# A change to a kernel

A Trainium2 kernel in raw Bass. Each change is traced through the code before it is run; then its result is given, and at the end why.

## The kernel

This version passes the check below. Parts that the changes do not touch are left out, as marked.

~~~python
from contextlib import ExitStack
import concourse.bass as bass
from concourse import mybir
P = 128
ALU = mybir.AluOpType
ACT = mybir.ActivationFunctionType
F32 = mybir.dt.float32
F32R = mybir.dt.float32r
I32 = mybir.dt.int32
BF16 = mybir.dt.bfloat16
AX_X = mybir.AxisListType.X
EPS = 1e-5
TILES = 4
BLK = TILES * P
def first(n):
    return isinstance(n, int) and n == 0
def attention(nc, x, ctxT, g_xattn, Wq, Wk, Wv, Wo, bo, x1_dram, xn2_dram):
    B, Nq, D = x.shape
    DC, KEYS = ctxT.shape[1:]
# ... lines 20 to 23 left out
    NC = D // P
    KP = DC // 2
    PK = 2 * KEYS
    NB = B * Nq // BLK
    KA = (PK - P) // 2
    CH = [(0, KA), (KA, P), (KA + P, KA)]
    MID = KEYS - KA
    assert MID == DH and PAIRS == 8 and NC == 2 and Nq == 2 * BLK
    with ExitStack() as ctx:
        def sb(name, shape, dt=F32):
            return ctx.enter_context(nc.sbuf_tensor(name, shape, dt))
        def sem(name):
            return ctx.enter_context(nc.semaphore(name))
        wq = [sb(f"wq_{s}", [P, NC, INNER], F32R) for s in ("hi", "lo")]
        wk = [sb(f"wk_{s}", [KP, 2, INNER], F32R) for s in ("hi", "lo")]
        wv = [sb(f"wv_{s}", [KP, 2, INNER], F32R) for s in ("hi", "lo")]
        wo = [sb(f"wo_{s}", [P, PAIRS, D], F32R) for s in ("hi", "lo")]
        cx = [sb(f"cx_{s}", [KP, 2, KEYS + P], F32R) for s in ("hi", "lo")]
        cx_raw = sb("cx_raw", [KP, 2, KEYS + P])
        kst = [sb(f"kst_{s}", [P, PAIRS, PK], F32R) for s in ("hi", "lo")]
        VW = 3 * DH + P
        vst = [sb(f"vst_{s}", [P, PAIRS, VW], F32R) for s in ("hi", "lo")]
        qT = [sb(f"qT_{s}", [P, 4, BLK], F32R) for s in ("hi", "lo")]
        prob = sb("prob", [P, 3, TILES, PK])
        pT = [sb(f"pT_{s}", [P, 3, BLK], F32R) for s in ("hi", "lo")]
        oT = [sb(f"oT_{s}", [P, PAIRS, BLK], F32R) for s in ("hi", "lo")]
        xw = sb("xw", [P, 3, TILES, D])
        xn = xw[:, 2]
        xT = [sb(f"xT_{s}", [P, NC, BLK], F32R) for s in ("hi", "lo")]
        ident = sb("ident", [P, P])
        tbo = sb("tbo", [P, D])
# ... lines 55 to 62 left out
        ps = ctx.enter_context(nc.psum_tensor("ps", [P, 8, 512], F32))
# ... lines 64 to 66 left out
        stage0 = prob[:, :].rearrange("p a t k -> p (a t k)")[:, 0:NC * INNER]
        stage1 = xw[:, 1:3].rearrange("p a t c -> p (a t c)")
        half = xw[:, 1].rearrange("p t c -> p (t c)")
        WEIGHTS = [(Wk, wk, KP, 2, stage0), (Wv, wv, KP, 2, stage1), (Wq, wq, P, NC, stage0)]
# ... lines 71 to 73 left out
        w_in = [sem(f"w{i}_in") for i in range(5)]
        ident0 = sem("ident0"); ident_done = sem("ident_done"); zeroed = sem("zeroed")
        w_hi = sem("w_hi"); w_lo = sem("w_lo")
        gate_in = sem("gate_in"); tg_done = sem("tg_done"); tbo_done = sem("tbo_done")
        cx_in = sem("cx_in"); cx_hi = sem("cx_hi"); cx_lo = sem("cx_lo")
        kv_done = sem("kv_done"); kv_hi = sem("kv_hi"); kv_lo = sem("kv_lo")
        x_in = sem("x_in"); ln1 = sem("ln1"); xn_done = sem("xn_done"); xb_done = sem("xb_done")
        xt_done = sem("xt_done"); xt_hi = sem("xt_hi"); xt_lo = sem("xt_lo")
        q_done = sem("q_done"); q_hi = sem("q_hi"); q_lo = sem("q_lo")
        s_done = sem("s_done"); max_done = sem("max_done"); exp_done = sem("exp_done")
        rden_done = sem("rden_done"); p_done = sem("p_done")
        t_done = sem("t_done"); pt_hi = sem("pt_hi"); pt_lo = sem("pt_lo")
        pv_done = sem("pv_done"); o_hi = sem("o_hi"); o_lo = sem("o_lo")
        wo_done = sem("wo_done"); x1_done = sem("x1_done"); ln2 = sem("ln2"); xn2_done = sem("xn2_done")
        x1_out = sem("x1_out"); xn2_out = sem("xn2_out")
        chain = sem("chain"); pool_go = sem("pool_go"); dve_go = sem("dve_go")
# ... lines 90 to 95 left out
        def _(sp):
            def load_ctx(b):
                sp.wait_ge(cx_lo, b + 1)
                sp.dma_start(cx_raw[:, :, 0:KEYS], cxb[b]).then_inc(cx_in, 16)
                sp.dma_start(cx_raw[:, :, KEYS:KEYS + MID], cxb[b, :, :, KA:KEYS]).then_inc(cx_in, 16)
                sp.dma_start(cx_raw[:, :, KEYS + MID:KEYS + P], cxb[b, :, :, 0:MID]).then_inc(cx_in, 16)
            def load_weight(i):
                w, _, p, m, stage = WEIGHTS[i]
# ... lines 104 to 111 stand in the diff
            load_weight(1)
            for i, before in ((2, 1), (3, 2), (4, 4)):
                sp.wait_ge(w_lo, before)
                load_weight(i)
            sp.wait_ge(w_lo, 5)
# ... lines 117 to 134 left out
        def _(pool):
# ... lines 136 to 138 left out
            pool.memset(ident[:, :], 0.0).then_inc(ident0, 1)
            pool.wait_ge(ident0, 1)
            pool.affine_select(out=ident[:, :], in_=ident[:, :], compare_op=ALU.not_equal, fill=1.0,
# ... lines 142 to 145 left out
            def apply_ln1(n, k):
# ... lines 147 to 149 left out
                for t in range(TILES):
                    pool.tensor_scalar(xn[:, t, :], xw[:, k, t, :], sc[0][:, 3, t:t + 1], sc[0][:, 4, t:t + 1],
                                       ALU.mult, ALU.add).then_inc(xn_done, 1)
            def add_bias(n, k):
                pool.wait_ge(xn_done, 4 * n + 5)
                pool.tensor_tensor(xw[:, k], xw[:, k], tbo[:, :].unsqueeze(1).broadcast_to([P, TILES, D]),
                                   ALU.add).then_inc(xb_done, 1)
            def apply_ln2(n, k, last):
# ... lines 158 to 161 left out
                for t in range(TILES):
                    i = pool.tensor_scalar(xn[:, t, :], xw[:, k, t, :], sc[1][:, 3, t:t + 1], sc[1][:, 4, t:t + 1],
                                           ALU.mult, ALU.add)
                i.then_inc(xn2_done, 1)
            def normalise(n, p):
                pool.wait_ge(rden_done, 8 * n + p + 1)
                pool.tensor_tensor(prob[:, p % 3].rearrange("p t (h k) -> p (t h) k", h=2),
                                   prob[:, p % 3].rearrange("p t (h k) -> p (t h) k", h=2),
                                   rden[:, p % 3].rearrange("p t h -> p (t h)").unsqueeze(2)
                                   .broadcast_to([P, 2 * TILES, KEYS]), ALU.mult).then_inc(p_done, 1)
# ... lines 172 to 195 left out
        def _(act):
            act.sem_inc(exp_done, 4)
            def weight_high(i):
                _, w, p, m, stage = WEIGHTS[i]
                act.wait_ge(w_in[i], 16)
                act.copy(w[0][:, :, :].rearrange("p k n -> p (k n)"), stage[0:p]).then_inc(w_hi, 1)
            def xt_high(n, c):
                act.wait_ge(xt_done, 2 * n + c + 1)
                act.copy(xT[0][:, c, :], ps[:, BQ, :]).then_inc(xt_hi, 1)
            def q_high(n, p):
                act.wait_ge(q_done, 8 * n + p + 1)
                act.copy(qT[0][:, p % 4, :], ps[:, BQ, :]).then_inc(q_hi, 1)
# ... lines 208 to 216 left out
            def pt_high(n, p, c):
                act.wait_ge(t_done, 3 * (8 * n + p) + c + 5)
                act.copy(pT[0][0:CH[c][1], c, :], ps[0:CH[c][1], BT + (3 * p + c) % 2, :]).then_inc(pt_hi, 1)
            def o_high(n, p):
                act.wait_ge(pv_done, 8 * n + p + 1)
                act.copy(oT[0][:, p, :], ps[:, BV, :]).then_inc(o_hi, 1)
            def cx_high(b):
                act.wait_ge(kv_done, 8 * b + 1)
                act.wait_ge(cx_in, 48 * b + 48)
                act.copy(cx[0][:, :, :], cx_raw[:, :, :]).then_inc(cx_hi, 1)
# ... lines 227 to 233 left out
            def v_high(b, j):
                r, c = V_PARTS[j]
                act.wait_ge(kv_done, 8 * b + j + 6)
                act.copy(vst[0][r, :, c], ps[r, BT + j, :].rearrange("p (a d) -> p a d", d=DH)).then_inc(kv_hi, 1)
            def step(n, b, k, p, last):
                change = k == 1 and not last
                ahead = (n, p + 2) if p < 6 else (n + 1, 0) if p == 7 and not last else None
                if p < 7:
                    exps(n, p + 1, 3)
                pt_high(n, p, 0)
                if p == 6 and not last:
                    xt_high(n + 1, 1)
                if ahead:
# ... lines 247 to 256 stand in the diff
                if p == 6 and change:
                    k_high(b + 1, 1)
                if p < 4:
                    q_high(n, p + 4)
                if p > 5 and not last:
                    q_high(n + 1, p - 6)
                pt_high(n, p, 2)
                if ahead:
                    exps(*ahead, 2)
                if p == 5 and not last:
                    xt_high(n + 1, 0)
                if p == 4 and change:
                    cx_high(b + 1)
                if p == 6 and change:
                    k_high(b + 1, 2)
                    k_high(b + 1, 3)
            def blk(n, b, k, last):
                for p in range(2, PAIRS):
                    step(n, b, k, p, last)
# ... lines 276 to 282 left out
                exps(n + 1, 1, 1)
                q_high(n + 1, 3)
                exps(n + 1, 1, 2)
                if k == 1:
                    for j in range(4):
# ... lines 288 to 295 stand in the diff
            act.wait_ge(zeroed, 4)
            for j in range(4):
                k_high(0, j)
            weight_high(2)
            xt_high(0, 0)
# ... lines 301 to 310 left out
            weight_high(3)
            step(0, 0, 0, 0, False)
            weight_high(4)
            step(0, 0, 0, 1, False)
# ... lines 315 to 320 left out
        def _(dve):
            def low(out, src, hi, done):
                dve.tensor_tensor(out, src, hi.bitcast(F32), ALU.subtract).then_inc(done, 1)
# ... lines 324 to 326 left out
            def weight_low(i):
                _, w, p, m, stage = WEIGHTS[i]
                dve.wait_ge(w_hi, i + 1)
                low(w[1][:, :, :].rearrange("p k n -> p (k n)"), stage[0:p],
                    w[0][:, :, :].rearrange("p k n -> p (k n)"), w_lo)
# ... lines 332 to 334 left out
            def scale_link(which, base, i, done):
# ... lines 336 to 342 left out
                elif i == 1:
                    r = dve.tensor_scalar(s[:, 0, :], v, EPS, None, ALU.add)
                elif i == 2:
                    r = dve.tensor_scalar(s[:, 1, :].bitcast(I32), s[:, 0, :].bitcast(I32), -0.5, float(0x5f3759df),
                                          ALU.mult, ALU.add)
                elif i == LINKS - 1:
                    r = dve.scalar_tensor_tensor(s[:, 4, :], m, -1.0, s[:, 3, :], ALU.mult, ALU.mult)
                elif kind == 0:
                    r = dve.tensor_tensor(s[:, 2, :], s[:, 1, :], s[:, 1, :], ALU.mult)
                elif kind == 1:
                    r = dve.scalar_tensor_tensor(s[:, 2, :], s[:, 2, :], -0.5, s[:, 0, :], ALU.mult, ALU.mult)
                else:
                    out = s[:, 1 if step_ < NEWTON - 1 else 3, :]
                    r = dve.scalar_tensor_tensor(out, s[:, 2, :], 1.5, s[:, 1, :], ALU.add, ALU.mult)
                r.then_inc(done if i == LINKS - 1 else chain, 1)
# ... lines 358 to 378 left out
            def xt_low(n, c):
                dve.wait_ge(xt_hi, 2 * n + c + 1)
                low(xT[1][:, c, :], ps[:, BQ, :], xT[0][:, c, :], xt_lo)
# ... lines 382 to 385 left out
            def recip(n, p):
                dve.wait_ge(exp_done, 4 * (8 * n + p) + 8)
                dve.reciprocal(rden[:, p % 3], den[:, p % 3]).then_inc(rden_done, 1)
# ... lines 389 to 398 left out
            def k_low(b, j):
                dve.wait_ge(kv_hi, 8 * b + j + 1)
                for h in range(2):
                    r = slice(h * DH, (h + 1) * DH)
                    part = kst[0][r, 2 * j:2 * j + 2, h * KEYS:(h + 1) * KEYS]
                    i = dve.scalar_tensor_tensor(kst[1][r, 2 * j:2 * j + 2, h * KEYS:(h + 1) * KEYS],
                                                 ps[r, j, 0:PK].rearrange("p (a k) -> p a k", a=2),
                                                 SCALE, part.bitcast(F32), ALU.mult, ALU.subtract)
# ... lines 407 to 411 left out
            def residual(n, k, t):
# ... lines 413 to 415 left out
                dve.scalar_tensor_tensor(xw[:, k, t, :], ps[:, BT + t, 0:D], tg[:, 0:1], xw[:, k, t, :],
                                         ALU.mult, ALU.add).then_inc(x1_done, 1)
            def step(n, b, k, p, last):
                change = k == 1 and not last
                ahead = (n, p + 2) if p < 6 else (n + 1, 0) if p == 7 and not last else None
                def between(t):
# ... lines 422 to 428 left out
                    if p == 4 and not last and t == 0:
                        x_stats(n + 1, 1 - k, 2)
                        x_stats(n + 1, 1 - k, 3)
                    if p == 4 and not last and t > 0:
                        for i in range((t - 1) * LINKS // 4, t * LINKS // 4):
# ... lines 434 to 454 stand in the diff
                    maxima(*ahead, 2)
                if p == 6 and change:
                    k_low(b + 1, 1)
                if p < 4:
                    q_low(n, p + 4)
# ... lines 460 to 473 left out
            def blk(n, b, k, last):
                for p in range(2, PAIRS):
                    step(n, b, k, p, last)
# ... lines 477 to 488 left out
                recip(n + 1, 0)
# ... lines 490 to 497 left out
                maxima(n + 1, 1, 3)
                residual(n, k, 3)
                if k == 1:
                    for j in range(4):
# ... lines 502 to 509 stand in the diff
                x_link(0, i)
            dve.sem_inc(chain, STAT)
            dve.wait_ge(tg_done, 1)
            dve.tensor_scalar(tbo[:, :], tbo[:, :], tg[:, 0:1], None, ALU.mult).then_inc(tbo_done, 1)
            weight_low(1)
# ... lines 515 to 517 left out
            weight_low(2)
# ... lines 519 to 522 left out
            for p in range(4):
                q_low(0, p)
                if p == 2:
                    recip(0, 0)
# ... lines 527 to 530 left out
            weight_low(3)
            step(0, 0, 0, 0, False)
            weight_low(4)
            step(0, 0, 0, 1, False)
# ... lines 535 to 540 left out
        def _(pe):
            def mm3(out, parts, first, last):
                n = 3 * len(parts)
                i = 0
                for a, b in parts:
                    for u, v in ((a[0], b[0]), (a[0], b[1]), (a[1], b[0])):
                        r = pe.matmul(out, u, v, start=first and i == 0, stop=last and i == n - 1)
                        i += 1
                return r
# ... lines 550 to 552 left out
            def transposes(n, c):
# ... lines 554 to 557 left out
                else:
                    pe.wait_ge(xt_lo, 2 * n + 1)
                for t in range(TILES):
                    i = pe.transpose(ps[:, BQ, t * P:(t + 1) * P], xn[:, t, c * P:(c + 1) * P], ident[:, :])
                i.then_inc(xt_done, 1)
            def project_q(n, b, k, p):
                if p == 0:
                    pe.wait_ge(xt_lo, 2 * n + 2)
# ... lines 566 to 571 left out
                mm3(ps[:, BQ, :], [(cut(wq, ALLP, c, slice(p * P, (p + 1) * P)), cut(xT, ALLP, c, ALLP))
                                   for c in range(NC)], True, True).then_inc(q_done, 1)
            def scores(n, b, k, p, t):
# ... lines 575 to 579 left out
                mm3(ps[:, t, 0:PK], [(cut(qT, ALLP, p % 4, slice(t * P, (t + 1) * P)), cut(kst, ALLP, p, ALLP))],
                    True, True).then_inc(s_done, 1)
            def transpose_p(n, b, k, p, c):
                c0, m = CH[c]
# ... lines 584 to 590 left out
                for t in range(TILES):
                    i = pe.transpose(ps[0:m, BT + (3 * p + c) % 2, t * P:(t + 1) * P],
                                     prob[:, p % 3, t, c0:c0 + m], ident[:, :])
                i.then_inc(t_done, 1)
            def values(n, b, k, p, c):
# ... lines 596 to 604 left out
                i = mm3(ps[:, BV, :], [(cut(vst, slice(0, m), p, cols), cut(pT, slice(0, m), c, ALLP))],
# ... lines 606 to 608 left out
            def out_proj(n, t, last):
                if t == 2 and not last:
                    pe.wait_ge(q_lo, 8 * n + 12)
                for p in range(PAIRS):
                    if t == 0 and p >= PAIRS - 2:
                        pe.wait_ge(o_lo, 8 * n + p + 2)
                    i = mm3(ps[:, BT + t, 0:D], [(cut(oT, ALLP, p, slice(t * P, (t + 1) * P)), cut(wo, ALLP, p, ALLP))],
                            p == 0, p == PAIRS - 1)
                i.then_inc(wo_done, 1)
            def project_k(b, j, n):
# ... lines 619 to 622 left out
                for a in range(2):
                    p = 2 * j + a
                    i = mm3(ps[:, j, a * KEYS:(a + 1) * KEYS],
# ... lines 626 to 628 left out
            def project_v(b, j, n):
# ... lines 630 to 635 left out
                mm3(ps[0:m, BT + j, :].rearrange("p (a d) -> p a d", d=DH),
                    [(cut(cx, ALLP, c, s), rhs[c]) for c in range(2)], True, True).then_inc(kv_done, 1)
            def step(n, b, k, p, last):
                change = k == 1 and not last
                here, nxt = (n, b, k), (n + 1, b + k, 1 - k)
                ahead = (*here, p + 2) if p < 6 else (*nxt, 0) if p == 7 and not last else None
                if ahead:
                    scores(*ahead, 0)
                if p == 6 and change:
                    project_k(b + 1, 0, n)
# ... lines 646 to 652 stand in the diff
                    values(*here, p - 1, 2)
                if ahead:
                    scores(*ahead, 1)
                if p == 6 and change:
                    project_k(b + 1, 1, n)
                transpose_p(*here, p, 1)
                if p >= 1 and not early:
                    values(*here, p - 1, 2)
                if ahead:
                    scores(*ahead, 2)
                if p == 6 and change:
                    project_k(b + 1, 2, n)
                if p < 4:
                    project_q(*here, p + 4)
                if p > 5 and not last:
                    project_q(*nxt, p - 6)
                transpose_p(*here, p, 2)
                if ahead:
                    scores(*ahead, 3)
                if p == 6 and change:
                    project_k(b + 1, 3, n)
                if p == 5 and not last:
                    transposes(n + 1, 0)
                values(*here, p, 0)
            def blk(n, b, k, last):
                nxt = (n + 1, b + k, 1 - k)
                for p in range(2, PAIRS):
                    step(n, b, k, p, last)
# ... lines 681 to 698 left out
                for p in range(2):
                    step(*nxt, p, False)
# ... lines 701 to 719 left out
            for p in range(2):
                step(0, 0, 0, p, False)
# ... lines 722 to 726 left out
def feed_forward(nc, comb, x1_dram, g_ffn, gateT, upT, downT, routerT, gate_sT, up_sT, down_sT, out):
    T, D2 = comb.shape
    D = D2 // 2
    E, _, H = gateT.shape
    NC, HC = D // P, H // P
    NT = T // P
    NB = T // BLK
    ST = NT + E - 1
    SC = ST + 3
    EW = 3 * H * NC
    OOB = float(2 * T)
    assert HC * D == NC * H and NC == 2 and NT * E <= 256 and SC % 2 == 0
    with ExitStack() as outer:
        W = outer.enter_context(nc.sbuf_tensor("W", [P, E * EW], F32))
        Wv = W[:, :].rearrange("p (e w) -> p e w", e=E)
        ident = outer.enter_context(nc.sbuf_tensor("ident2", [P, P], F32))
        tg = outer.enter_context(nc.sbuf_tensor("tg2", [P, 1], F32))
        slot_token = outer.enter_context(nc.sbuf_tensor("slot_token", [P, SC], I32))
        tile_expert = outer.enter_context(nc.sbuf_tensor("tile_expert", [P, SC], I32))
        shared_and_route(nc, comb, x1_dram, g_ffn, gateT, upT, downT, routerT, gate_sT, up_sT, down_sT,
                         Wv, ident, tg, slot_token, tile_expert, OOB)
        routed_experts(nc, comb, W, ident, tg, slot_token, tile_expert, out, E, EW, H, T, ST)
def shared_and_route(nc, comb, x1_dram, g_ffn, gateT, upT, downT, routerT, gate_sT, up_sT, down_sT,
                     Wv, ident, tg, slot_token, tile_expert, OOB):
    T, D = comb.shape[0], comb.shape[1] // 2
    E, _, H = gateT.shape
    NC, HC, NT, NB = D // P, H // P, T // P, T // BLK
    SC = slot_token.shape[1]
    with ExitStack() as ctx:
        def sb(name, shape, dt=F32):
            return ctx.enter_context(nc.sbuf_tensor(name, shape, dt))
        def sem(name):
            return ctx.enter_context(nc.semaphore(name))
        xT = sb("xT_all", [P, NC, T])
        wg = [sb(f"wg_{s}", [P, NC, H], F32R) for s in ("hi", "lo")]
        wu = [sb(f"wu_{s}", [P, NC, H], F32R) for s in ("hi", "lo")]
        wd = [sb(f"wd_{s}", [P, HC, D], F32R) for s in ("hi", "lo")]
        xs = [sb(f"xs_{s}", [P, 2, NC, BLK], F32R) for s in ("hi", "lo")]
        hT = [sb(f"hT_{s}", [P, HC, BLK], F32R) for s in ("hi", "lo")]
# ... lines 766 to 773 left out
        sg = work[:, 2048:3072].rearrange("p (a c) -> p a c", a=2)
# ... lines 775 to 777 left out
        rTs = [sb(f"rT_{s}", [P, NC, E], F32R) for s in ("hi", "lo")]
        gate = sb("gate2", [P, 1])
        before = sb("before", [P, P], BF16)
# ... lines 781 to 802 left out
        ps = ctx.enter_context(nc.psum_tensor("ps2", [P, 8, 512], F32))
        LT, LOG, RANK, TAB = 4, 6, 7, 0
        sh_in = sem("sh_in"); rt_in = sem("rt_in"); rt_lo = sem("rt_lo"); g_in = sem("g_in"); consts = sem("consts")
        sh_hi = sem("sh_hi"); sh_lo = sem("sh_lo"); w_in = sem("w_in"); w_in_last = sem("w_in_last")
        xl_in = [sem(f"xl_in{k}") for k in range(2)]; xt_ps = sem("xt_ps"); x_kept = [sem(f"x_kept{c}") for c in range(NC)]
        logits = sem("logits"); onehot_done = sem("onehot_done"); rank_done = sem("rank_done")
        lt_ps = sem("lt_ps"); lt_sb = sem("lt_sb"); rank_read = sem("rank_read"); table_read = sem("table_read")
        place_done = sem("place_done"); table_done = sem("table_done"); tg_done = sem("tg2_done")
        link_s = sem("link2"); xs_hi = sem("xs_hi"); xs_lo = sem("xs_lo")
        gu_done = sem("gu_done"); silu_done = sem("silu_done"); h_done = sem("h_done")
        h_hi = sem("h_hi"); h_lo = sem("h_lo"); y_done = sem("y_done"); base_done = sem("base_done")
        x1_in = [sem(f"x1_in{k}") for k in range(2)]; base_out = [sem(f"base_out{k}") for k in range(2)]; go = sem("go2"); routed = sem("routed")
# ... lines 815 to 825 left out
        def _(sp):
# ... lines 827 to 833 left out
            with sp.Fori(0, NB // 2 - 1) as i:
                for k in range(2):
                    sp.wait_ge(xt_ps, 4 * i + 2 * k + 2)
# ... lines 837 to 843 left out
            sp.wait_ge(xt_ps, 2 * NB)
# ... lines 845 to 857 left out
        def _(pool):
            pool.sem_inc(h_lo, 2)
            pool.memset(ident[:, :], 0.0).then_inc(go, 1)
# ... lines 861 to 878 left out
            def h_low(n, j):
                pool.wait_ge(h_hi, 4 * n + j + 1)
                pool.tensor_tensor(hT[1][:, j, :], hf[:, j % 2, :], hT[0][:, j, :].bitcast(F32),
                                   ALU.subtract).then_inc(h_lo, 1)
# ... lines 883 to 888 left out
        def _(act):
            act.wait_ge(g_in, 16)
            act.activation(tg[:, :], gate[:, :], ACT.Tanh).then_inc(tg_done, 1)
            def rows_high(i, k):
                for c in range(NC):
                    act.wait_ge(xt_ps, 4 * i + 2 * k + c + 1)
                    if c == 0:
                        act.copy(xT[:, 0, bass.ds(i * (2 * BLK) + k * BLK, BLK)], ps[:, 2 * k, :])\
                           .then_inc(x_kept[0], 1)
                    act.copy(xs[0][:, k, c, :], ps[:, 2 * k + c, :]).then_inc(xs_hi, 1)
            def weight_high(j):
                w = (wg, wu, wd)[j]
                act.wait_ge(sh_in, 48)
                act.copy(w[0][:, :, :].rearrange("p k n -> p (k n)"), stage[:, j * 1024:(j + 1) * 1024])\
                   .then_inc(sh_hi, 1)
            def logits_out(i, k):
                act.wait_ge(lt_ps, 2 * i + k + 1)
                act.copy(lt[:, k, :], ps[0:E, LT + k, :]).then_inc(lt_sb, 1)
            def x_high(n, k):
                act.copy(xs[0][:, k], xT[:, :, bass.ds(n * BLK, BLK)]).then_inc(xs_hi, 1)
# ... lines 909 to 922 left out
            def silu(n, j):
                act.wait_ge(gu_done, 4 * n + j + 1)
                act.activation(sg[:, j % 2, :], ps[:, 2 * (j % 2), :], ACT.Silu).then_inc(silu_done, 1)
            def high(n, j):
                act.wait_ge(h_done, 4 * n + j + 1)
                act.copy(hT[0][:, j, :], hf[:, j % 2, :]).then_inc(h_hi, 1)
# ... lines 929 to 951 left out
        def _(dve):
# ... lines 953 to 962 left out
            def rows_low(i, k):
                for c in range(NC):
                    dve.wait_ge(xs_hi, 4 * i + 2 * k + c + 1)
                    dve.tensor_tensor(xs[1][:, k, c, :], ps[:, 2 * k + c, :], xs[0][:, k, c, :].bitcast(F32),
                                      ALU.subtract).then_inc(xs_lo, 1)
                dve.tensor_copy(xT[:, 1, bass.ds(i * (2 * BLK) + k * BLK, BLK)], ps[:, 2 * k + 1, :])\
                   .then_inc(x_kept[1], 1)
            def weight_low(j):
                w = (wg, wu, wd)[j]
                dve.wait_ge(sh_hi, j + 1)
                dve.tensor_tensor(w[1][:, :, :].rearrange("p k n -> p (k n)"), stage[:, j * 1024:(j + 1) * 1024],
                                  w[0][:, :, :].rearrange("p k n -> p (k n)").bitcast(F32),
                                  ALU.subtract).then_inc(sh_lo, 1)
            def x_low(n, k):
                dve.wait_ge(xs_hi, n + 2 * NB + 1)
                dve.tensor_tensor(xs[1][:, k], xT[:, :, bass.ds(n * BLK, BLK)], xs[0][:, k].bitcast(F32),
                                  ALU.subtract).then_inc(xs_lo, 1)
# ... lines 980 to 988 left out
            def gated(n, j):
                dve.wait_ge(h_lo, 4 * n + j + 1)
                dve.wait_ge(silu_done, 4 * n + j + 1)
                dve.tensor_tensor(hf[:, j % 2, :], ps[:, 2 * (j % 2) + 1, :], sg[:, j % 2, :],
                                  ALU.mult).then_inc(h_done, 1)
            def add_base(n, i, k):
                dve.wait_ge(x1_in[k], 16 * i + 16)
                for t in range(TILES):
                    dve.wait_ge(y_done, 4 * n + t + 1)
                    dve.scalar_tensor_tensor(base[:, k, t, :], ps[:, 4 + t, 0:D], tg[:, 0:1], base[:, k, t, :],
                                             ALU.mult, ALU.add).then_inc(base_done, 1)
# ... lines 1000 to 1030 left out
            dve.tensor_scalar(tile_expert[:, :], et[:, :], float(E - 1), None, ALU.min).then_inc(routed, 1)
# ... lines 1032 to 1052 left out
            dve.tensor_scalar(colv[:, :, 0:SC], col1, token1[:, 0:1], None, ALU.mult).then_inc(place_done, 1)
# ... lines 1054 to 1060 left out
            dve.scalar_tensor_tensor(tab[:, 1, :], ps[:, TAB, SC:2 * SC], float(P), tab[:, 0, :],
                                     ALU.mult, ALU.add).then_inc(table_read, 1)
# ... lines 1063 to 1070 left out
            def blk(i, k, last):
# ... lines 1072 to 1079 left out
                if not last:
                    gated(n + 1, 1)
# ... lines 1082 to 1087 left out
        def _(pe):
            def mm3(out, parts, first, last):
                n = 3 * len(parts)
                i = 0
                for a, b in parts:
                    for u, v in ((a[0], b[0]), (a[0], b[1]), (a[1], b[0])):
                        r = pe.matmul(out, u, v, start=first and i == 0, stop=last and i == n - 1)
                        i += 1
                return r
            def transposes(i, k):
                pe.wait_ge(xl_in[k], 16 * i + 16)
                for c in range(NC):
                    for t in range(TILES):
                        r = pe.transpose(ps[:, 2 * k + c, t * P:(t + 1) * P], xl[:, k, t, c * P:(c + 1) * P],
                                         ident[:, :])
                    r.then_inc(xt_ps, 1)
            def block_logits(i, k):
                pe.wait_ge(xs_lo, 4 * i + 2 * k + 2)
                pe.wait_ge(x_kept[1], 2 * i + k + 1)
                mm3(ps[0:E, LT + k, :], [([w[:, c, :] for w in rTs], [w[:, k, c, :] for w in xs])
                                         for c in range(NC)], True, True).then_inc(lt_ps, 1)
            def logit_rows(i, k):
                pe.wait_ge(lt_sb, 2 * i + k + 1)
                for t in range(TILES):
                    r = pe.matmul(ps[:, LOG, bass.ds(i * (2 * TILES * E) + (k * TILES + t) * E, E)],
                                  lt[:, k, t * P:(t + 1) * P], ident[0:E, 0:E], start=True, stop=True)
                return r
            def gate_up(n, k, j):
                if j == 0:
                    pe.wait_ge(xs_lo, 2 * NB + n + 1)
                for m, w in enumerate((wg, wu)):
                    r = mm3(ps[:, 2 * (j % 2) + m, :],
                            [([v[:, c, j * P:(j + 1) * P] for v in w], [v[:, k, c, :] for v in xs])
                             for c in range(NC)], True, True)
                r.then_inc(gu_done, 1)
            def down(n, j):
                pe.wait_ge(h_lo, 4 * n + j + 3)
                for t in range(TILES):
                    if j == 0:
                        pe.wait_ge(base_done, 4 * n + t + 1)
                    r = mm3(ps[:, 4 + t, 0:D], [([v[:, j, t * P:(t + 1) * P] for v in hT], [v[:, j, :] for v in wd])],
                            j == 0, j == HC - 1)
                    if j == HC - 1:
                        r.then_inc(y_done, 1)
# ... lines 1132 to 1166 left out
            def blk(n, k, last, table=False):
                down(n, 0)
                pe.wait_ge(h_done, 4 * n + 1)
                gate_up(n, k, 2)
                down(n, 1)
                pe.wait_ge(h_done, 4 * n + 2)
                gate_up(n, k, 3)
                down(n, 2)
                if not last:
                    pe.wait_ge(h_done, 4 * n + 3)
# ... lines 1177 to 1179 left out
                down(n, 3)
                if not last:
                    pe.wait_ge(h_done, 4 * n + 4)
# ... lines 1183 to 1186 left out
                blk(2 * i, 0, False)
                blk(2 * i + 1, 1, False)
            blk(NB - 2, 0, False)
            blk(NB - 1, 1, True)
def routed_experts(nc, comb, W, ident, tg, slot_token, tile_expert, out, E, EW, H, T, ST):
# ... lines 1192 to 1198 stand in the diff
        def sem(name):
            return ctx.enter_context(nc.semaphore(name))
# ... lines 1201 to 1210 stand in the diff
        cleared = sem("cleared")
# ... lines 1212 to 1219 stand in the diff
            step(0, 1)
            step(0, 2)
# ... lines 1222 to 1227 stand in the diff
            def gather(j, r):
                i = j * LOOP + r
                col = i if isinstance(i, int) else pool.snap(i)
                if r >= RING:
                    pool.wait_ge(og_done, i - 3)
                if r >= 2:
                    pool.wait_ge(rows_in[(r - 2) % RING], 16 * (j * (LOOP // RING) + (r - 2) // RING + 1))
                    pool.sem_inc(issue, 1)
                pool.tensor_copy(gidx[r % 2][:, :], slot_token[:, bass.ds(col, 1)]).then_inc(g_idx, 1)
                pool.wait_ge(g_idx, i + 1)
                pool.sem_inc(issue, 1)
                pool.indirect_dma_start(rows[r % RING][:, :], None, comb,
                                        bass.IndirectOffsetOnAxis(gidx[r % 2][:, 0:1], 0),
                                        bounds_check=last_token, oob_is_err=False).then_inc(rows_in[r % RING], 16)
            def scatter(j, r):
                i = j * LOOP + r
                col = i if isinstance(i, int) else pool.snap(i)
                if r >= 2:
                    pool.wait_ge(out_sent[r % 2], 16 * (j * (LOOP // 2) + r // 2))
                    pool.sem_inc(issue, 1)
                pool.tensor_copy(sidx[r % 2][:, :], slot_token[:, bass.ds(col, 1)]).then_inc(s_idx, 1)
                pool.wait_ge(s_idx, i + 1)
                pool.wait_ge(og_done, i + 1)
                pool.sem_inc(issue, 1)
# ... lines 1252 to 1358 stand in the diff
    attention(nc, ins['x'], ins['ctx_768'], ins['g_xattn'], ins['L0_xattn_Wq'], ins['L0_xattn_Wk'],
              ins['L0_xattn_Wv'], ins['L0_xattn_Wo'], ins['L0_xattn_bo'], x1, comb[:, 0:dim])
    feed_forward(nc, comb, x1, ins['g_ffn'], ins['L0_ffn_gate'], ins['L0_ffn_up'], ins['L0_ffn_down'],
                 ins['L0_ffn_router'], ins['L0_ffn_w_gate_s'], ins['L0_ffn_w_up_s'], ins['L0_ffn_w_down_s'], out)
_INS = {
# ... lines 1364 to 1387 left out
~~~

## The check

Each version is built for the chip and then run in the instruction-level simulator with its race detector on. The run must end, and the outputs must be finite and agree with the reference within bounds. A version can fail by a data race, a semaphore race, a deadlock, NaN or inf, wrong values, a read of memory that it has not written, or a refusal by the build. The simulator fills memory that was never written with NaN and refuses most reads of bytes that still belong to an earlier tile. The race detector takes semaphore waits and drains, with what follows from them, as order. Queue order serves between TensorE's matmuls and transposes, except in the row-tile case below; on another engine it does not order a compute instruction's write after an earlier compute instruction's read, whatever the distance. It also counts as data races, when nothing orders them, two engines on one PSUM bank and 32-partition quadrant, reads included; two matmuls from different row tiles of one tiling mode into one bank and quadrant; and two Pool instructions in which different Q7 cores both read or both write the same 16 partitions, the cores being counted from each operand's start partition. A wait on an engine's compute instruction covers its earlier compute instructions. Most reads of SBUF or PSUM bytes last written under another tensor's name are refused, padding included.

## Change 1, to the kernel above

~~~diff
--- before.py
+++ after.py
@@ -104,8 +104,8 @@
                 sp.dma_start(stage[0:p].rearrange("p (k n) -> p k n", k=m),
                              w.rearrange("(k p) n -> p k n", p=p)).then_inc(w_in[i], 16)
             sp.sem_inc(cx_lo, 1)
+            load_weight(0)
             load_ctx(0)
-            load_weight(0)
             sp.dma_start(xw[:, 0], xb[0]).then_inc(x_in, 16)
             sp.dma_start(gate[:, :], g_xattn.rearrange("(a b) -> a b", a=1).broadcast_to([P, 1])).then_inc(gate_in, 16)
             sp.dma_start(tbo[:, :], bo.rearrange("(a b) -> a b", a=1).broadcast_to([P, D])).then_inc(gate_in, 16)
@@ -247,10 +247,10 @@
                     exps(*ahead, 0)
                 if p == 6 and change:
                     k_high(b + 1, 0)
-                if p in (4, 5):
+                if p == 4:
                     o_high(n, p - 1)
                 pt_high(n, p, 1)
-                if p >= 1 and p not in (4, 5):
+                if p >= 1 and p != 4:
                     o_high(n, p - 1)
                 if ahead:
                     exps(*ahead, 1)
@@ -288,8 +288,8 @@
                         v_high(b + 1, j)
                 for p in range(2):
                     step(n + 1, b + k, 1 - k, p, False)
+            weight_high(0)
             cx_high(0)
-            weight_high(0)
             act.wait_ge(gate_in, 32)
             act.activation(tg[:, :], gate[:, :], ACT.Tanh).then_inc(tg_done, 1)
             weight_high(1)
@@ -434,21 +434,21 @@
                             x_link(n + 1, i)
                 if ahead:
                     maxima(*ahead, 0)
+                if p < 7:
+                    recip(n, p + 1)
                 between(0)
                 pt_low(n, p, 0)
                 if p == 6 and not last:
                     xt_low(n + 1, 1)
-                if p < 7:
-                    recip(n, p + 1)
                 between(1)
                 if p == 6 and change:
                     k_low(b + 1, 0)
-                if p in (4, 5):
+                if p == 4:
                     o_low(n, p - 1)
                 if ahead:
                     maxima(*ahead, 1)
                 pt_low(n, p, 1)
-                if p >= 1 and p not in (4, 5):
+                if p >= 1 and p != 4:
                     o_low(n, p - 1)
                 between(2)
                 if ahead:
@@ -502,8 +502,8 @@
                         v_low(b + 1, j)
                 for p in range(2):
                     step(n + 1, b + k, 1 - k, p, False)
+            weight_low(0)
             cx_low(0)
-            weight_low(0)
             for t in range(TILES):
                 x_stats(0, 0, t)
             for i in range(LINKS):
@@ -646,7 +646,7 @@
                 transpose_p(*here, p, 0)
                 if p == 6 and not last:
                     transposes(n + 1, 1)
-                early = p in (4, 5)
+                early = p == 4
                 if p >= 1:
                     values(*here, p - 1, 1)
                 if early:
@@ -1192,7 +1192,9 @@
     D = comb.shape[1] // 2
     NC, HC = D // P, H // P
     RING = LOOP = 4
-    assert (ST - 3) % LOOP == 0
+    GU = NC * H
+    QD = GU // 4
+    assert (ST - 3) % LOOP == 0 and HC * D == GU
     with ExitStack() as ctx:
         def sb(name, shape, dt=F32):
             return ctx.enter_context(nc.sbuf_tensor(name, shape, dt))
@@ -1201,10 +1203,11 @@
         rows = [sb(f"rows{i}", [P, 2 * D]) for i in range(RING)]
         gidx = [sb(f"gidx{i}", [P, 1], I32) for i in range(2)]
         sidx = [sb(f"sidx{i}", [P, 1], I32) for i in range(2)]
-        xT = sb("xT3", [P, 2, NC * P])
+        w3 = [sb(f"w3_{s}", [P, 2, 3, GU], F32R) for s in ("hi", "lo")]
+        xT = [sb(f"xT3_{s}", [P, 2, NC * P], F32R) for s in ("hi", "lo")]
         sg = sb("sg3", [P, 2, H])
-        h = sb("h3", [P, 2, H])
-        hT = sb("hT3", [P, 2, HC * P])
+        h = sb("h3", [P, H])
+        hT = [sb(f"hT3_{s}", [P, HC * P], F32R) for s in ("hi", "lo")]
         og = [sb(f"og{i}", [P, D]) for i in range(2)]
         ps = ctx.enter_context(nc.psum_tensor("ps3", [P, 8, 512], F32))
         XB, HB, YB = 4, 5, 6
@@ -1212,8 +1215,11 @@
         g_idx = sem("g_idx"); s_idx = sem("s_idx"); issue = sem("issue")
         rows_in = [sem(f"rows_in{i}") for i in range(RING)]
         out_sent = [sem(f"out_sent{i}") for i in range(2)]
-        xt_ps = sem("xt3_ps"); xt_sb = sem("xt3_sb"); gate_done = sem("gate3"); up_done = sem("up3"); silu_done = sem("silu3")
-        h_done = sem("h3_done"); ht_ps = sem("ht3_ps"); ht_sb = sem("ht3_sb"); y_done = sem("y3")
+        w3_hi = [sem(f"w3_hi{m}") for m in range(3)]; w3_lo = [sem(f"w3_lo{m}") for m in range(3)]
+        down_lo = sem("down_lo")
+        xt_ps = sem("xt3_ps"); xt_hi = sem("xt3_hi"); xt_lo = sem("xt3_lo")
+        gate_done = sem("gate3"); up_done = sem("up3"); silu_done = sem("silu3"); h_done = sem("h3_done")
+        ht_ps = sem("ht3_ps"); ht_hi = sem("ht3_hi"); ht_lo = sem("ht3_lo"); y_done = sem("y3")
         og_done = sem("og3")
         block = ctx.enter_context(nc.Block())
         def steps(eng, step):
@@ -1222,6 +1228,16 @@
             with eng.Fori(0, (ST - 3) // LOOP) as j:
                 for r in range(3, 3 + LOOP):
                     step(j, r)
+        END = ((ST - 3) // LOOP, 2)
+        def raw(eng, j, r, m, c0=0, c1=GU):
+            e = eng.value_load(tile_expert[0:1, bass.ds(j * LOOP + r, 1)], min_val=0, max_val=E - 1)
+            at = eng.snap(e * EW)
+            if m == 2:
+                return W[:, bass.ds(at + 2 * GU + c0, c1 - c0)]
+            return W[:, bass.ds(at, 2 * GU)].rearrange("p (c m h) -> p c m h", c=NC, m=2)[:, :, m, :]
+        def part(s, r, m, c0=0, c1=GU):
+            w = w3[s][:, r % 2, m, c0:c1]
+            return w if m == 2 else w.rearrange("p (c h) -> p c h", c=NC)
         @block.gpsimd
         def _(pool):
             last_token = pool.to_reg(T - 1)
@@ -1252,107 +1268,161 @@
                 pool.indirect_dma_start(out, bass.IndirectOffsetOnAxis(sidx[r % 2][:, 0:1], 0), og[r % 2][:, :],
                                         None, bounds_check=last_token, oob_is_err=False)\
                     .then_inc(out_sent[r % 2], 16)
+            def down_low(j, r):
+                w = raw(pool, j, r, 2, QD)
+                pool.wait_ge(w3_hi[2], j * LOOP + r + 1)
+                pool.tensor_tensor(part(1, r, 2, QD), w, part(0, r, 2, QD).bitcast(F32),
+                                   ALU.subtract).then_inc(down_lo, 1)
             for i in range(RING):
                 pool.memset(rows[i][:, :], 0.0).then_inc(cleared, 1)
             pool.wait_ge(cleared, RING)
             for i in range(3):
                 gather(0, i)
             def step(j, r):
+                down_low(j, r - 1)
                 gather(j, r + 2)
-                scatter(j, r - 1)
+                if r >= 2:
+                    scatter(j, r - 2)
             steps(pool, step)
-            scatter((ST - 3) // LOOP, 2)
+            down_low(*END)
+            scatter(END[0], END[1] - 1)
+            scatter(*END)
             for k in range(2):
                 pool.wait_ge(out_sent[k], 16 * ((ST + 1 - k) // 2))
         @block.scalar
         def _(act):
-            def rows_out(j, r):
+            def weights_high(j, r, m):
+                i = j * LOOP + r
+                w = raw(act, j, r, m)
+                if r >= 2:
+                    act.wait_ge((gate_done, up_done, y_done)[m], i - 1)
+                act.copy(part(0, r, m), w).then_inc(w3_hi[m], 1)
+            def rows_high(j, r):
                 act.wait_ge(xt_ps, j * LOOP + r + 1)
-                act.copy(xT[:, r % 2, :], ps[:, XB, 0:NC * P]).then_inc(xt_sb, 1)
+                act.copy(xT[0][:, r % 2, :], ps[:, XB, 0:NC * P]).then_inc(xt_hi, 1)
             def silu(j, r):
                 i = j * LOOP + r
                 act.wait_ge(gate_done, i + 1)
                 if r >= 2:
                     act.wait_ge(h_done, i - 1)
                 act.activation(sg[:, r % 2, :], ps[:, 2 * (r % 2), :], ACT.Silu).then_inc(silu_done, 1)
+            def h_high(j, r):
+                act.wait_ge(ht_ps, j * LOOP + r + 1)
+                act.copy(hT[0][:, :], ps[:, HB, :]).then_inc(ht_hi, 1)
             def step(j, r):
+                weights_high(j, r + 1, 0)
                 silu(j, r)
-                rows_out(j, r + 1)
-            rows_out(0, 0)
+                rows_high(j, r + 1)
+                if r >= 1:
+                    h_high(j, r - 1)
+                weights_high(j, r + 1, 1)
+                weights_high(j, r, 2)
+            weights_high(0, 0, 0)
+            weights_high(0, 0, 1)
+            rows_high(0, 0)
             step(0, 0)
             steps(act, step)
+            h_high(*END)
         @block.vector
         def _(dve):
-            def step(j, r):
-                i = j * LOOP + r - 1
-                r = r - 1
+            def weights_low(j, r, m, c1=GU):
+                w = raw(dve, j, r, m, 0, c1)
+                dve.wait_ge(w3_hi[m], j * LOOP + r + 1)
+                dve.tensor_tensor(part(1, r, m, 0, c1), w, part(0, r, m, 0, c1).bitcast(F32),
+                                  ALU.subtract).then_inc(w3_lo[m], 1)
+            def rows_low(j, r):
+                dve.wait_ge(xt_hi, j * LOOP + r + 1)
+                dve.tensor_tensor(xT[1][:, r % 2, :], ps[:, XB, 0:NC * P], xT[0][:, r % 2, :].bitcast(F32),
+                                  ALU.subtract).then_inc(xt_lo, 1)
+            def gated(j, r):
+                i = j * LOOP + r
                 dve.wait_ge(silu_done, i + 1)
                 dve.wait_ge(up_done, i + 1)
-                dve.tensor_tensor(h[:, r % 2, :], ps[:, 2 * (r % 2) + 1, :], sg[:, r % 2, :], ALU.mult)\
-                   .then_inc(h_done, 1)
-                dve.wait_ge(ht_ps, i + 1)
-                dve.tensor_copy(hT[:, r % 2, :], ps[:, HB, :]).then_inc(ht_sb, 1)
+                dve.tensor_tensor(h[:, :], ps[:, 2 * (r % 2) + 1, :], sg[:, r % 2, :], ALU.mult).then_inc(h_done, 1)
+            def h_low(j, r):
+                dve.wait_ge(ht_hi, j * LOOP + r + 1)
+                dve.tensor_tensor(hT[1][:, :], ps[:, HB, :], hT[0][:, :].bitcast(F32), ALU.subtract)\
+                   .then_inc(ht_lo, 1)
+            def add(j, r):
                 if r >= 2:
                     dve.wait_ge(out_sent[r % 2], 16 * (j * (LOOP // 2) + r // 2))
-                dve.wait_ge(y_done, i + 1)
+                dve.wait_ge(y_done, j * LOOP + r + 1)
                 dve.scalar_tensor_tensor(og[r % 2][:, :], ps[:, YB + r % 2, 0:D], tg[:, 0:1],
                                          rows[r % RING][:, D:2 * D], ALU.mult, ALU.add).then_inc(og_done, 1)
+            def step(j, r):
+                weights_low(j, r + 1, 0)
+                rows_low(j, r + 1)
+                if r >= 1:
+                    h_low(j, r - 1)
+                gated(j, r)
+                weights_low(j, r + 1, 1)
+                if r >= 1:
+                    add(j, r - 1)
+                weights_low(j, r, 2, QD)
+            weights_low(0, 0, 0)
+            weights_low(0, 0, 1)
+            rows_low(0, 0)
+            step(0, 0)
             steps(dve, step)
-            step((ST - 3) // LOOP, 3)
+            h_low(*END)
+            add(*END)
         @block.tensor
         def _(pe):
+            def mm3(out, parts):
+                n = 3 * len(parts)
+                i = 0
+                for a, b in parts:
+                    for u, v in ((a[0], b[0]), (a[0], b[1]), (a[1], b[0])):
+                        k = pe.matmul(out, u, v, start=i == 0, stop=i == n - 1)
+                        i += 1
+                return k
             def transposes(j, r):
-                i = j * LOOP + r
                 pe.wait_ge(rows_in[r % RING], 16 * (j * (LOOP // RING) + r // RING + 1))
                 if r >= 1:
-                    pe.wait_ge(xt_sb, i)
+                    pe.wait_ge(xt_lo, j * LOOP + r)
                 for c in range(NC):
                     k = pe.transpose(ps[:, XB, c * P:(c + 1) * P], rows[r % RING][:, c * P:(c + 1) * P], ident[:, :])
                 k.then_inc(xt_ps, 1)
-            def expert_at(i):
-                e = pe.value_load(tile_expert[0:1, bass.ds(i, 1)], min_val=0, max_val=E - 1)
-                return pe.snap(e * EW)
-            def product(j, r, m, at, done):
-                for c in range(NC):
-                    k = pe.matmul(ps[:, 2 * (r % 2) + m, :], xT[:, r % 2, c * P:(c + 1) * P],
-                                  W[:, bass.ds(at + (2 * c + m) * H, H)], start=c == 0, stop=c == NC - 1)
-                k.then_inc(done, 1)
+            def product(j, r, m, done):
+                pe.wait_ge(w3_lo[m], j * LOOP + r + 1)
+                mm3(ps[:, 2 * (r % 2) + m, :],
+                    [([v[:, r % 2, c * P:(c + 1) * P] for v in xT], [v[:, r % 2, m, c * H:(c + 1) * H] for v in w3])
+                     for c in range(NC)]).then_inc(done, 1)
             def h_transposes(j, r):
                 i = j * LOOP + r
                 pe.wait_ge(h_done, i + 1)
                 if r >= 1:
-                    pe.wait_ge(ht_sb, i)
+                    pe.wait_ge(ht_lo, i)
                 for c in range(HC):
-                    k = pe.transpose(ps[:, HB, c * P:(c + 1) * P], h[:, r % 2, c * P:(c + 1) * P], ident[:, :])
+                    k = pe.transpose(ps[:, HB, c * P:(c + 1) * P], h[:, c * P:(c + 1) * P], ident[:, :])
                 k.then_inc(ht_ps, 1)
             def down(j, r):
                 i = j * LOOP + r
-                at = expert_at(i)
-                pe.wait_ge(ht_sb, i + 1)
+                pe.wait_ge(w3_lo[2], i + 1)
+                pe.wait_ge(down_lo, i + 1)
+                pe.wait_ge(ht_lo, i + 1)
                 if r >= 2:
                     pe.wait_ge(og_done, i - 1)
-                for c in range(HC):
-                    k = pe.matmul(ps[:, YB + r % 2, 0:D], hT[:, r % 2, c * P:(c + 1) * P],
-                                  W[:, bass.ds(at + 2 * NC * H + c * D, D)], start=c == 0, stop=c == HC - 1)
-                k.then_inc(y_done, 1)
+                mm3(ps[:, YB + r % 2, 0:D],
+                    [([v[:, c * P:(c + 1) * P] for v in hT], [v[:, r % 2, 2, c * D:(c + 1) * D] for v in w3])
+                     for c in range(HC)]).then_inc(y_done, 1)
             def step(j, r):
                 i = j * LOOP + r
-                at = expert_at(i)
-                pe.wait_ge(xt_sb, i + 1)
+                pe.wait_ge(xt_lo, i + 1)
                 if r >= 2:
                     pe.wait_ge(h_done, i - 1)
-                product(j, r, 0, at, gate_done)
+                product(j, r, 0, gate_done)
                 transposes(j, r + 1)
                 if r >= 1:
                     h_transposes(j, r - 1)
-                product(j, r, 1, at, up_done)
+                product(j, r, 1, up_done)
                 if r >= 1:
                     down(j, r - 1)
             transposes(0, 0)
             step(0, 0)
             steps(pe, step)
-            h_transposes((ST - 3) // LOOP, 2)
-            down((ST - 3) // LOOP, 2)
+            h_transposes(*END)
+            down(*END)
 def program(nc, ins, out, tokens, dim):
     comb = nc.dram_tensor("comb_dram", (tokens, 2 * dim), F32).ap()
     x1 = nc.dram_tensor("x1_dram", (tokens, dim), F32).ap()
~~~

### Trace

1. Hunks in order.
- SP: `load_weight(0)` now precedes `load_ctx(0)`. Touches stage0 (`prob`), `cx_raw`, `w_in[0]`, `cx_in`.
- ACT and DVE attention steps: at p=5 `o_high`/`o_low` follow `pt_*(n,p,1)`. Touches `oT`, bank BV, `o_hi`, `o_lo`.
- ACT and DVE prologue: weight 0 now precedes the context split.
- DVE: `recip(n,p+1)` moves above `between(0)` and `pt_low(n,p,0)`. Touches `rden`, `den`.
- PE: `early` is only p=4, so `values(4,2)` follows `transpose_p(5,1)`.
- Routed experts: `w3`, split `xT` and `hT`, single `h`; new semaphores `w3_hi`, `w3_lo`, `down_lo`, `xt_hi`, `xt_lo`, `ht_hi`, `ht_lo`; `END`, `raw`, `part`. Pool gets `down_low` and scatters one step later; ACT, DVE and PE loops are rewritten around three-product matmuls.

2. Prologue swap. `load_weight(0)` signals `w_in[0]`; `weight_high(0)` waits for 16 there and `weight_low(0)` for `w_hi` 1. `load_ctx(0)` waits `cx_lo` 1, met by `sp.sem_inc(cx_lo, 1)`. ACT's `cx_high(0)` waits `cx_in` 48. All three engines swap alike, so no cycle forms. The weight-2 load into stage0 waits `w_lo` 1, still the first weight. PE's first waits before `project_k` are left out, so whether one leaned on the old order cannot be read here.

3. Step p=5. PE: `values(4,1)`, `transpose_p(5,1)`, `values(4,2)`, `transpose_p(5,2)`. Could `pt_high(5,2)` overwrite a `pT` that `values(4,2)` still reads? It waits the `t_done` of transpose (5,2), issued after `values(4,2)`; matmuls finish in order. ACT and DVE carry the same swap, and `o_low(4)` still precedes PE's `values(5,0)`.

4. `recip` moved. It needs `exps(n,p+1,3)`, ACT's first item in the step, ahead of `pt_high(n,p,0)`, on which DVE blocks next anyway. The links ACT may need from step 4's `between` are done before step 6's recip. No cycle appears in the printed lines.

5. Shapes in the experts. Stage slices of 1024 give NC*H=1024, so H=512, D=256, HC=4, GU=1024, QD=256, EW=3072. The old gate/up offset (2c+m)*H is the view `(c m h)`; the old down offset 2*NC*H is 2*GU. Pool's slice ends at 2048+1024=3072, inside the expert. Index ST, read by the prefetch on the last step, lies below SC=ST+3. `w3` takes 49152 bytes per partition; E is not printed, so no total is formed.

6. Weight buffers. `weights_high(i,0)` for i=2 waits `gate_done` 1: product 0 finished, and it had waited `w3_lo[0]`, so DVE's read of the high part is over too. For m=2 it waits `y_done` i-1, and down waited both `w3_lo[2]` and `down_lo`. DVE writes low columns 0..255 and Pool 256..1023, disjoint. The count i+1 is correct for r=0, 1, 2 and a middle trip i=4j+r.

7. Single `h` and `hT`. Does `gated(1)` overwrite `h` under transposes of 0? DVE's earlier `h_low(0)` waited `ht_hi` 1, which ACT raised after `ht_ps` 1; ordered. `h_high(1)` waits `ht_ps` 2; PE issues `h_transposes(1)` in step 2 after `down(0)` in step 1. `h_transposes(1)` waits `ht_lo` 1 before rewriting bank 5. Bank 4 is rewritten only after `xt_lo`.

8. Deadlock. Pool at step i does `down_low(i-1)`, which needs ACT's `weights_high(i-1,2)` at the end of ACT step i-1, which needs gather i, issued in Pool step i-2. Then `gather(i+2)` waits `og_done` i-1, needing `down(i-2)` and so `down_low(i-2)`, already issued. It runs on.

9. Scatter. The code guards reuse of the index buffer only with `if r >= 2: pool.wait_ge(out_sent[r % 2], ...)`, before `pool.tensor_copy(sidx[r % 2]...)`. Formerly the loop called `scatter(j, r - 1)` with 2..5, and the tail used 2. Now the loop passes 1..4, and the tail calls `scatter(END[0], END[1] - 1)`, r=1. With r=1 and j≥1 the wait is skipped though `sidx[1]` has been used.

10. Is the loop case ordered otherwise? At j≥1, r=1, s=4j+1. Just before, `gather(j,5)` waits `og_done` 4j+2, so `add(s)` is over. That add ran as `add(j-1,5)` and waited `out_sent[1]` ≥ 16*2j, i.e. odd scatters 1..4j-1 landed. So scatter s-2 is finished before the copy. Inside the loop the missing wait is covered.

11. The tail. ST-3 is a multiple of 4, so ST-2 is odd and also uses `sidx[1]`, last used by `scatter(ST-4)`. Pool's order: step ST-2 ends with scatter ST-4; step ST-1 does `down_low(ST-2)`, `gather(ST+1)`, `scatter(ST-3)`; then `down_low(ST-1)` and `scatter(ST-2)`. The final gather waits `og_done` ST-2, i.e. `add(ST-3)`, which waited even scatter ST-5. Scatter ST-3 waits the same pair. Neither speaks of ST-4.

12. Could `down_low(*END)` bring it? It waits `w3_hi[2]` ST. ACT got there after `y_done` ST-2 (PE `down(ST-3)`, which saw `og_done` ST-4), `ht_ps` ST-1 and `xt_ps` ST+1. PE's waits before those reach DVE's `gated(ST-2)` and `weights_low(ST-1,1)`, both ahead of `add(ST-3)`. Only `add(ST-2)` waits for scatter ST-4, and Pool awaits that with `pool.wait_ge(og_done, i + 1)` after the copy. The copy into `sidx[1]` therefore has no order against the scatter's index read.

13. Would queue order save it? The scatter is an asynchronous DMA; the Trainium skill's DMA page makes its full semaphore count the completion signal, and nothing Pool awaits before the copy stands for it. Waits on `g_idx` and `s_idx` cover copies, not the DMA. With T at least 1024, NT≥8, so ST>3 and the second use is real.

14. Weighing: the buffers, counts and queues of the experts close; the hidden prologue waits stay unknown. The found fault is a write to `sidx[1]` at the tail, unordered after scatter ST-4's read, present on every schedule as a missing order. Values would probably come out right, so the detector is what should report it. Forecast: a data race; the remaining doubt is whether the detector counts the index read as part of the DMA.

Verdict before the run: it fails with a data race (chance of passing: 14 in 100).

### Result

The version failed with a data race.

~~~text
RaceCondition: Single-core race (core 0)
WRITE(sidx1) without proper synchronization with prior op READ(sidx1) that updates out_sent1 to 288, but this WRITE only waited on out_sent1 >= 272.
Prior Instruction I-8017 :  PL DMACopy out=[dt.float32@out_0_dram_set:[[256, 4096], [1, 256]]] in=[dt.float32@og1_set:[[256, 128], [1, 256]], dt.int32@sidx1_set:[[1, 128], [1, 1]], R[Pool_val_4095_7775]] queue=qPoolDynamic mode=Copy oob_is_err=False cce_op=AluOpType.bypass single_packet=False ant_dge_precooked=False  update:S[out_sent1]+=16
Current Instruction I-8086 :  PL TensorCopy out=[dt.int32@sidx1_set:[[1, 128], [1, 1]]] in=[dt.int32@slot_token_set+37:[[42, 128], [1, 1]]]  update:S[s_idx]++1
~~~

## Trying a fix

Steps 9, 11 and 12 found it: I-8086 is the `sidx1` copy of `scatter(END[0], END[1] - 1)`, and I-8017 is scatter ST-4, which raises `out_sent1` to 288; only 272 was awaited. The tail call needs r at least 2; the loop's r=1 is covered (step 10).

~~~diff
--- before.py
+++ after.py
@@ -1286,5 +1286,5 @@
             steps(pool, step)
             down_low(*END)
-            scatter(END[0], END[1] - 1)
+            scatter(END[0] - 1, LOOP + 1)
             scatter(*END)
             for k in range(2):
~~~

The pair (END[0] - 1, LOOP + 1) names the same slot, ST-2, with r=5, so the guard waits for 16 * 2 * END[0], the 288 of the message, before the copy. The scatter behind it is already issued, so no cycle arises, and the parities and other counts stay. The failure came at the tail, after the loop had run; what remains is a late second fault or a wrong value, which seems unlikely. Chance of passing: 90 in 100.

The patched version passed the check.

The run confirms that the one tail wait closes the race and that no second fault shows behind it in the check; the patched version was not run on a chip. The patch cures the fault: slot, parity and data stay. It gives up just the freedom to copy that index before scatter ST-4 lands. The whole change stays, and the loop's r=1 needs no mending.

## Why change 1 failed

The rule is the check's, seen in the message: waits or drains, or what follows from them, must order a compute instruction's write after an earlier DMA's read, and queue order on Pool does not stand in for them. The DMA page likewise makes the full semaphore count the completion signal.

In the kernel before the change the loop's scatters had r from 2 to 5 and the tail r=2, so the guard skipped its wait just at the true first uses.

Harm on a chip was not tried and stays unclear.

The trace in hindsight. Steps 9 to 12 decided it, and the cause is the real one. Recounted, steps 10 and 11 hold: with ST=39, ST-4 is 35, and the last gather reaches only `add(36)`.

Step 12, "reach DVE's `gated(ST-2)` and `weights_low(ST-1,1)`": ACT's waits reach `gated(37)`, but `weights_low(38,1)` feeds `product(38,1)`, whose `up_done` 39 ACT has not awaited there. The finding stands.

Step 12, "Only `add(ST-2)` waits for scatter ST-4": Pool's closing loop also does, with `out_sent[1]` at 304, though too late.

Step 3's claim about `values(5,0)`, step 4's links and step 2's PE waits rest on left-out lines; the pass of the patched version settles them for the check. Step 13's bound on T agrees with the printed assert `Nq == 2 * BLK`, which is 1024. The doubt about the index read is settled: the detector counts it.

To carry over. When a software pipeline is shifted by a step, evaluate each call's local index, in the loop and in the tail, against guards such as `if r >= 2:`; a small r with a late trip number skips a buffer-reuse wait meant to be skipped only at the first use. Such a call is safe where other waits give the same order, as they do in the loop (step 10).
